# State sum moved wholly to GpSimd, general PSUM ring widened to four banks, and evacuations issued one step late

A Trainium2 kernel in raw Bass, reviewed for correctness before it was run.

## The reference

~~~python
import numpy as np
import jax
import jax.numpy as jnp
def _softmax(x, axis=-1):
    return jax.nn.softmax(x, axis=axis)
def _gelu(x):
    return jax.nn.gelu(x, approximate=True)
def _silu(x):
    return jax.nn.silu(x)
def _sigmoid(x):
    return jax.nn.sigmoid(x)
def _layernorm(x, axis=-1, eps=1e-05):
    m = jnp.mean(x, axis=axis, keepdims=True)
    v = jnp.var(x, axis=axis, keepdims=True)
    return (x - m) / jnp.sqrt(v + eps)
def _scatter_add(tgt, idx, src, axis=0):
    return tgt.at[idx].add(src)
def _segment_sum(src, seg, n):
    return jax.ops.segment_sum(src, seg, n)
kernel_name = 'mk_sandwich_d1_jaxref_r4_d6cbc8'
def setup_inputs(seed: int=0):
    np.random.seed(seed)
    _w = jnp.asarray
    def _L0_attn_setup():
        import jax, jax.numpy as jnp
        import numpy as np
        B, T, D, N, R = (2, 512, 256, 16, 64)
        key = jax.random.key(seed)
        ks = jax.random.split(key, 8)
        sc = 0.02
        return {'x': jax.random.normal(ks[0], (B, T, D), jnp.float32), 'W_in': jax.random.normal(ks[1], (2 * D, D), jnp.float32) * sc, 'conv_w': jax.random.normal(ks[2], (D, 3), jnp.float32) * sc, 'W_x': jax.random.normal(ks[3], (R + 2 * N, D), jnp.float32) * sc, 'W_dt': jax.random.normal(ks[4], (D, R), jnp.float32) * sc, 'b_dt': jnp.ones((D,), jnp.float32), 'A_log': jnp.full((D, N), -2.0, jnp.float32), 'D_param': jnp.ones((D,), jnp.float32), 'W_C': jax.random.normal(ks[5], (D, N), jnp.float32) * sc, 'W_out': jax.random.normal(ks[6], (D, D), jnp.float32) * sc}
    _L0_attn_in = _L0_attn_setup()
    def _L0_ffn_setup():
        import jax, jax.numpy as jnp
        import numpy as np
        TOP_K = 2
        key = jax.random.key(seed)
        ks = jax.random.split(key, 6)
        B, S, H, F, E = (4, 512, 256, 1024, 8)
        x = jax.random.normal(ks[0], (B, S, H), dtype=jnp.float32)
        gate_w = jax.random.normal(ks[1], (E, H), dtype=jnp.float32) * 0.02
        W1 = jax.random.normal(ks[2], (E, H, F), dtype=jnp.float32) * (1.0 / np.sqrt(H))
        b1 = jnp.zeros((E, F), dtype=jnp.float32)
        W2 = jax.random.normal(ks[3], (E, F, H), dtype=jnp.float32) * (1.0 / np.sqrt(F))
        b2 = jnp.zeros((E, H), dtype=jnp.float32)
        sW1 = jax.random.normal(ks[4], (H, F), dtype=jnp.float32) * (1.0 / np.sqrt(H))
        sb1 = jnp.zeros((F,), dtype=jnp.float32)
        sW2 = jax.random.normal(ks[5], (F, H), dtype=jnp.float32) * (1.0 / np.sqrt(F))
        sb2 = jnp.zeros((H,), dtype=jnp.float32)
        return {'x': x, 'gate_w': gate_w, 'W1': W1, 'b1': b1, 'W2': W2, 'b2': b2, 'sW1': sW1, 'sb1': sb1, 'sW2': sW2, 'sb2': sb2}
    _L0_ffn_in = _L0_ffn_setup()
    _d = {'L0_attn_x': _L0_attn_in['x'], 'L0_attn_W_in': _L0_attn_in['W_in'], 'L0_attn_conv_w': _L0_attn_in['conv_w'], 'L0_attn_W_x': _L0_attn_in['W_x'], 'L0_attn_W_dt': _L0_attn_in['W_dt'], 'L0_attn_b_dt': _L0_attn_in['b_dt'], 'L0_attn_A_log': _L0_attn_in['A_log'], 'L0_attn_D_param': _L0_attn_in['D_param'], 'L0_attn_W_C': _L0_attn_in['W_C'], 'L0_attn_W_out': _L0_attn_in['W_out'], 'L0_ffn_gate_w': _L0_ffn_in['gate_w'], 'L0_ffn_W1': _L0_ffn_in['W1'], 'L0_ffn_b1': _L0_ffn_in['b1'], 'L0_ffn_W2': _L0_ffn_in['W2'], 'L0_ffn_b2': _L0_ffn_in['b2'], 'L0_ffn_sW1': _L0_ffn_in['sW1'], 'L0_ffn_sb1': _L0_ffn_in['sb1'], 'L0_ffn_sW2': _L0_ffn_in['sW2'], 'L0_ffn_sb2': _L0_ffn_in['sb2']}
    _x0 = _d['L0_attn_x']
    _d['L0_attn_x'] = jax.random.normal(jax.random.fold_in(jax.random.key(seed), 1), (4, 1024, 256), dtype=_x0.dtype)
    del _x0
    return _d
def reference(L0_attn_x, L0_attn_W_in, L0_attn_conv_w, L0_attn_W_x, L0_attn_W_dt, L0_attn_b_dt, L0_attn_A_log, L0_attn_D_param, L0_attn_W_C, L0_attn_W_out, L0_ffn_gate_w, L0_ffn_W1, L0_ffn_b1, L0_ffn_W2, L0_ffn_b2, L0_ffn_sW1, L0_ffn_sb1, L0_ffn_sW2, L0_ffn_sb2):
    def _L0_attn_ref(x, W_in, conv_w, W_x, W_dt, b_dt, A_log, D_param, W_C, W_out):
        import jax, jax.numpy as jnp
        import numpy as np
        B, T, D, N, R = (2, 512, 256, 16, 64)
        xz = jnp.einsum('btd,ed->bte', x, W_in)
        xc, z = jnp.split(xz, 2, axis=-1)
        xp = jnp.pad(xc, ((0, 0), (1, 1), (0, 0)))
        xconv = xp[:, :-2] * conv_w[:, 0] + xp[:, 1:-1] * conv_w[:, 1] + xp[:, 2:] * conv_w[:, 2]
        xs = jax.nn.silu(xconv)
        x_dbl = jnp.einsum('btd,ed->bte', xs, W_x)
        dt_param = x_dbl[..., :R]
        Bp = x_dbl[..., R:R + N]
        Cp = x_dbl[..., R + N:]
        dt = jax.nn.softplus(dt_param @ W_dt.T + b_dt) + 1e-05
        A_disc = jnp.exp(-jnp.exp(A_log)[None, None] * dt[..., None])
        Bx = Bp[:, :, None, :] * dt[..., None] * xs[..., None]
        C = Cp @ W_C.T
        def step(s, inp):
            A_t, Bx_t = inp
            s = A_t * s + Bx_t
            return (s, s.sum(-1))
        s0 = jnp.zeros((x.shape[0], D, N), x.dtype)
        _, ssum = jax.lax.scan(step, s0, (A_disc.transpose(1, 0, 2, 3), Bx.transpose(1, 0, 2, 3)))
        ssum = ssum.transpose(1, 0, 2)
        y = C * ssum + D_param * xs
        return jnp.einsum('btd,ed->bte', y, W_out) * jax.nn.silu(z)
    def _L0_ffn_ref(x, gate_w, W1, b1, W2, b2, sW1, sb1, sW2, sb2):
        import jax, jax.numpy as jnp
        import numpy as np
        TOP_K = 2
        B, S, H = x.shape
        E = gate_w.shape[0]
        x_flat = x.reshape(-1, H)
        logits = x_flat @ gate_w.T
        probs = jax.nn.softmax(logits.astype(jnp.float32), axis=-1)
        top_w, sel = jax.lax.top_k(probs, TOP_K)
        top_w = top_w / jnp.sum(top_w, axis=-1, keepdims=True)
        combine = jnp.sum(jax.nn.one_hot(sel, E, dtype=top_w.dtype) * top_w[..., None], axis=1)
        combine = combine.astype(x.dtype)
        h = jax.nn.gelu(jnp.einsum('th,ehf->tef', x_flat, W1) + b1[None], approximate=False)
        y = jnp.einsum('tef,efh->teh', h, W2) + b2[None]
        out = jnp.einsum('teh,te->th', y, combine)
        sh = jax.nn.gelu(x_flat @ sW1 + sb1, approximate=False)
        out = out + sh @ sW2 + sb2
        return out.reshape(B, S, H)
    x = L0_attn_x
    x = x + _layernorm(_L0_attn_ref(_layernorm(x, axis=-1), L0_attn_W_in, L0_attn_conv_w, L0_attn_W_x, L0_attn_W_dt, L0_attn_b_dt, L0_attn_A_log, L0_attn_D_param, L0_attn_W_C, L0_attn_W_out), axis=-1)
    x = x + _layernorm(_L0_ffn_ref(_layernorm(x, axis=-1), L0_ffn_gate_w, L0_ffn_W1, L0_ffn_b1, L0_ffn_W2, L0_ffn_b2, L0_ffn_sW1, L0_ffn_sb1, L0_ffn_sW2, L0_ffn_sb2), axis=-1)
    return x
_drawn_inputs = setup_inputs
def setup_inputs(seed=0):
    import zlib
    import numpy as np
    out = dict(_drawn_inputs(seed))
    spreads = {'L0_attn_b_dt': (1.0, 0.6),
     'L0_attn_A_log': (-2.0, 0.6),
     'L0_attn_D_param': (1.0, 0.2),
     'L0_ffn_b1': (0.0, 0.1),
     'L0_ffn_b2': (0.0, 0.1),
     'L0_ffn_sb1': (0.0, 0.1),
     'L0_ffn_sb2': (0.0, 0.1)}
    factors = {'L0_attn_W_x': 50.436, 'L0_attn_W_dt': 64.0, 'L0_attn_W_C': 47.309}
    for name, (base, spread) in spreads.items():
        noise = np.random.default_rng([zlib.crc32(name.encode()), seed]).standard_normal(out[name].shape)
        drawn = base * np.exp(spread * noise) if base else spread * noise
        out[name] = jnp.asarray(drawn.astype(out[name].dtype))
    for name, factor in factors.items():
        out[name] = (out[name] * factor).astype(out[name].dtype)
    return out
~~~

## The kernel before

This version passed the check below.

Parts that the change does not touch are left out, as marked.

~~~python
import concourse.bass as bass
from concourse import mybir
from contextlib import ExitStack
T, D, F, E, NB, TB = 4096, 256, 1024, 8, 4, 1024
NTOK = T // 128
ROWS = 256
NTILE = (2 * T + E * (ROWS - 1)) // ROWS
NCOL = NTILE * ROWS // 128
CI, CT, CO, CM8, CTH, CTI, CMH, CEP, CP, CR, CV = 0, 128, 256, 384, 392, 408, 448, 456, 457, 458, 586
CW = 650
class Queues:
    ENGINES = ("tensor", "vector", "scalar", "gpsimd", "sync")
    def __init__(self, sem):
        self.items = {e: [] for e in self.ENGINES}
        self.sems = {e: sem("s_" + e) for e in self.ENGINES}
        self.count = {e: 0 for e in self.ENGINES}
    def op(self, engine, fn, *after):
        self.count[engine] += 1
        self.items[engine].append((fn, after, self.sems[engine], 1))
        return (self.sems[engine], self.count[engine], engine)
    def bare(self, engine, fn, *after):
        self.items[engine].append((fn, after, None, 0))
# ... lines 23 to 39 left out
class Ring:
    def __init__(self, bufs):
        self.bufs, self.free, self.at = bufs, [() for _ in bufs], -1
        self.held = set()
    def take(self):
        assert len(self.held) < len(self.bufs)
        self.at = (self.at + 1) % len(self.bufs)
# ... lines 47 to 49 left out
        return self.at, self.bufs[self.at], self.free[self.at]
    def give(self, i, *after):
        self.held.discard(i)
        self.free[i] = after
def build(nc, x, W_inT, conv_w, W_xT, W_dtT, b_dt, A_log, D_param, W_CT, W_outT, gate_wT,
          W1, b1, W2, b2, sW1, sb1, sW2, sb2, cst, sel, out):
    f32, bf16, i32, u32 = mybir.dt.float32, mybir.dt.bfloat16, mybir.dt.int32, mybir.dt.uint32
    ALU, ACT, AX = mybir.AluOpType, mybir.ActivationFunctionType, mybir.AxisListType
    x1_d = nc.dram_tensor("x1_d", [T, D], f32, kind="Internal").ap()
    xn_d = nc.dram_tensor("xn_d", [T, D], f32, kind="Internal").ap()
    sh_d = nc.dram_tensor("sh_d", [T, D], f32, kind="Internal").ap()
    z_d = nc.dram_tensor("z_d", [2 * T, D], f32, kind="Internal").ap()
    ctx = ExitStack()
    with ctx:
        def sb(name, shape, dt=f32):
            return ctx.enter_context(nc.sbuf_tensor(name, shape, dt))
        def sem(name):
            return ctx.enter_context(nc.semaphore(name))
        lanes = {}
        def lane(name):
            if name not in lanes:
                lanes[name] = Lane(sem("l_" + name))
            return lanes[name]
        q = Queues(sem)
        op, dma = q.op, q.dma
        C = sb("C", [128, CW])
        SEL = sb("SEL", [96, 16], bf16)
        ident, tri, ones = C[:, CI:CI + 128], C[:, CT:CT + 128], C[:, CO:CO + 128]
        iom8, thr, tidx = C[:, CM8:CM8 + 8], C[:, CTH:CTH + 16], C[:, CTI:CTI + NTILE]
        mhalf, eps, prow = C[:, CMH:CMH + 8], C[:, CEP:CEP + 1], C[:, CP:CP + 1]
        i128, vtok = C[:, CR:CR + 128], C[:, CV:CV + 64]
        wxz = sb("wxz", [128, 2, 512])
        wx = sb("wx", [128, 2, 176])
        wdc = sb("wdc", [80, 256])
        wout = sb("wout", [128, 2, 256])
        wg = sb("wg", [128, 2, 8])
# ... lines 86 to 90 left out
        s2 = sb("s2", [128, 8, D])
        sb1t = sb("sb1t", [128, 8])
        sb2t = sb("sb2t", [128, D])
        lg = sb("lg", [128, NTOK, 8])
# ... lines 95 to 102 left out
        ARENA = 45060
        arena = sb("arena", [128, ARENA])
        at = [0]
        def cut(n):
            at[0] += n
            assert at[0] <= ARENA, at[0]
            return arena[:, at[0] - n:at[0]]
        PSUM = ctx.enter_context(nc.psum_tensor("psum", [128, 8 * 512], f32))
        PS = [PSUM[:, 512 * i:512 * i + 512] for i in range(8)]
        def load(dst, src, name="w"):
            return dma("sync", lane(name), lambda e: e.dma_start(dst, src))
        def rows8(a):
            return a.rearrange("(j p) d -> p j d", p=128)
        ringN = Ring([cut(2048).rearrange("p (c t) -> p c t", c=2) for _ in range(2)])
        hT = cut(2048).rearrange("p (f t) -> p f t", f=8)
        ringO = Ring([cut(512).rearrange("p (j d) -> p j d", j=2) for _ in range(2)])
        kept = at[0]
        ringX1 = Ring([cut(512).rearrange("p (j d) -> p j d", j=2) for _ in range(2)])
        TA = cut(2052)
        TBb = cut(2048)
        xnb = TA[:, 0:2048].rearrange("p (j d) -> p j d", j=8)
        xcp = TA.rearrange("p (c t) -> p c t", c=2)
        btmp = [TA[0:96, 0:1024], TA[0:96, 1024:2048]]
        xnT = TBb.rearrange("p (c t) -> p c t", c=2)
        spt = xnT
        xs, dts = [[cut(2048).rearrange("p (c t) -> p c t", c=2) for _ in range(2)] for _ in range(2)]
        us = cut(2048).rearrange("p (c t) -> p c t", c=2)
        zsl = [cut(2048).rearrange("p (j d) -> p j d", j=8) for _ in range(2)]
        dcb = [cut(1024) for _ in range(2)]
        bst = [cut(512).bitcast(bf16) for _ in range(2)]
        ringA = Ring([cut(1024) for _ in range(4)])
        ringS = Ring([cut(1024) for _ in range(6)])
        PA, PB = cut(2048), cut(2048)
        yb = PA.rearrange("p (c t) -> p c t", c=2)
        gb = nb = PB.rearrange("p (j d) -> p j d", j=8)
        Cs = cut(1024)
        gen = Ring(PS[6:8])
        bbr = Ring([PSUM[:, 0:1024], PSUM[:, 1024:2048]])
        ssum = PSUM[:, 2048:3072]
        st = {"ln": 0, ("ln", 0): (), ("ln", 1): (), "TA": (), "TB": (), "PA": (), "PB": (), "hT": (), "Cs": (), "u": [(), ()]}
        R = {}
        x_t = {}
        def load_x(b):
            for h in range(4):
                x_t[b, h] = dma("sync", lane(f"x{h}"), lambda e, h=h: e.dma_start(
                    xnb[:, 2 * h:2 * h + 2, :], rows8(x[b])[:, 2 * h:2 * h + 2, :]), *st["TA"])
        load_x(0)
        load(C[:, :], cst)
        load(cw[:, :, :], conv_w.rearrange("(c p) k -> p c k", p=128))
        t_c = load(wxz[:, :, :], W_inT.rearrange("(c p) e -> p c e", p=128))
        z_wx = op("gpsimd", lambda e: e.memset(wx[:, :, :], 0.0))
        wxv = W_xT.rearrange("(c p) e -> p c e", p=128)
        pieces = [(0, 0, 64), (64, 80, 16)] + [(80 + 32 * g, 64, 16) for g in range(3)]
        for to, fr, n in pieces:
            t_wx = dma("sync", lane("wx"), lambda e, to=to, fr=fr, n=n: e.dma_start(
                wx[:, :, to:to + n], wxv[:, :, fr:fr + n]), z_wx)
        load(wdc[0:64, :], W_dtT, "v")
        load(wdc[64:80, :], W_CT, "v")
        load(bdt[:, :], b_dt, "v")
        load(nea[:, :, :], A_log.rearrange("(c p) n -> p c n", p=128), "v")
# ... lines 163 to 167 left out
        load(s2[:, :, :], sW2.rearrange("(c p) h -> p c h", p=128), "s")
        load(sb1t[:, :], sb1, "s")
        t_s = load(sb2t[:, :], sb2.unsqueeze(0).to_broadcast([128, D]), "s")
        def exp_ln():
            q.bare("scalar", lambda e: e.preload_act_table_set("natural_log_exp_and_others"))
        exp_ln()
        t_ea = op("scalar", lambda e: e.activation(nea[:, :, :], nea[:, :, :], ACT.Exp), t_v)
        t_nea = op("vector", lambda e: e.tensor_scalar(
            nea[:, :, :], nea[:, :, :], -1.0, None, ALU.mult), t_ea)
        def layernorm(src, dst, w, *ready, free=()):
            u = st["ln"] = (st["ln"] + 1) % 2
            stats, mv, rs, nm = stats2[u], mv2[u], rs2[u], nm2[u]
            for j in range(8):
                t = op("vector", lambda e, j=j: e.bn_stats(stats[:, j, :], src(j)), *ready[j])
            for j in range(8):
                t = op("vector", lambda e, j=j: e.bn_aggr(mv[:, j, :], stats[:, j, :]), t, *st["ln", u])
            t = op("vector", lambda e: e.tensor_scalar(rs[:, :], mv[:, :, 1], eps, None, ALU.add), t)
            t = op("gpsimd", lambda e: e.tensor_tensor(rs[:, :], rs[:, :], mhalf, ALU.pow), t)
            yield
            t = op("vector", lambda e: e.scalar_tensor_tensor(
                nm[:, :], mv[:, :, 0], -1.0, rs[:, :], ALU.mult, ALU.mult), t)
            for j in range(8):
                w.append(op("scalar", lambda e, j=j: e.activation(
                    dst(j), src(j), ACT.Identity, bias=nm[:, j:j + 1], scale=rs[:, j:j + 1]), t, *free))
            st["ln", u] = (w[-1],)
            yield
        def transposed(src, dst, after, free, w):
            for h in range(2):
                w.append([])
                for c in range(2):
                    i, ps, fr = gen.take()
                    for j in range(4):
                        t = op("tensor", lambda e, j=j, c=c, h=h, ps=ps: e.transpose(
                            ps[:, 128 * j:128 * j + 128], src(4 * h + j)[:, 128 * c:128 * c + 128],
                            ident), t_c, after[4 * h + j], *fr)
                    t = op("scalar", lambda e, c=c, h=h, ps=ps: e.copy(
                        dst[:, c, 512 * h:512 * h + 512], ps), t, *free)
                    gen.give(i, t)
                    w[h].append(t)
                    yield
        def prep_a(b):
            r = R[b] = {"xt": [], "a": []}
            w, xt, a = [], r["xt"], r["a"]
            yield from layernorm(lambda j: xnb[:, j, :], lambda j: xnb[:, j, :], w,
                                 *[(x_t[b, j // 2], t_c) for j in range(8)])
            yield from transposed(lambda j: xnb[:, j, :], xnT, w, st["TB"], xt)
            a += [op("gpsimd", lambda e: e.memset(xcp[:, :, 0:1], 0.0), xt[1][1]),
                  op("gpsimd", lambda e: e.memset(xcp[:, :, 1025:1026], 0.0), xt[1][1])]
            for c in range(2):
                for h in range(2):
                    i, ps, fr = gen.take()
                    for k in range(2):
                        t = op("tensor", lambda e, c=c, h=h, k=k, ps=ps: e.matmul(
                            ps, wxz[:, k, 128 * c:128 * c + 128],
                            xnT[:, k, 512 * h:512 * h + 512], start=k == 0, stop=k == 1), *xt[h], *fr)
                    t = op("scalar", lambda e, c=c, h=h, ps=ps: e.copy(
                        xcp[:, c, 1 + 512 * h:513 + 512 * h], ps), t, xt[1][1])
                    gen.give(i, t)
                    a.append(t)
                    yield
        def prep_b(b):
            p, r = b % 2, R[b]
            xt, a = r["xt"], r["a"]
            cv, txs = [], []
            def conv(c):
                t = op("vector", lambda e: e.tensor_scalar(
                    xs[p][:, c, :], xcp[:, c, 1:1025], cw[:, c, 1:2], None, ALU.mult), *a, *st.get(f"xs{p}", ()))
                t = op("vector", lambda e: e.scalar_tensor_tensor(
                    xs[p][:, c, :], xcp[:, c, 0:1024], cw[:, c, 0:1], xs[p][:, c, :], ALU.mult, ALU.add), t)
                cv.append(op("vector", lambda e: e.scalar_tensor_tensor(
                    xs[p][:, c, :], xcp[:, c, 2:1026], cw[:, c, 2:3], xs[p][:, c, :], ALU.mult, ALU.add), t))
            def gate():
                for g in range(4):
                    i, ps, fr = gen.take()
                    for j in range(2):
                        for k in range(2):
                            t = op("tensor", lambda e, g=g, j=j, k=k, ps=ps: e.matmul(
                                ps[:, 256 * j:256 * j + 256], xnT[:, k, 128 * (2 * g + j):128 * (2 * g + j) + 128],
                                wxz[:, k, 256:512], start=k == 0, stop=k == 1), *xt[1], *fr)
                    z = op("scalar", lambda e, g=g, ps=ps: e.copy(
                        zsl[p][:, 2 * g:2 * g + 2, :], ps), t, *st.get(f"zs{p}", ()))
                    gen.give(i, z)
                    if g % 2 == 0:
                        conv(g // 2)
                    yield
                st["TB"] = (t,)
                r["z"] = z
            yield from gate()
            for c in range(2):
                txs.append(op("scalar", lambda e, c=c: e.activation(
                    xs[p][:, c, :], xs[p][:, c, :], ACT.Silu), cv[c]))
            r["xs"] = txs[1]
# ... lines 260 to 262 left out
            for h in range(2):
                sl = slice(512 * h, 512 * h + 512)
                i, ps, fr = gen.take()
                for k in range(2):
                    t = op("tensor", lambda e, sl=sl, k=k, ps=ps: e.matmul(
                        ps[0:80, :], wx[:, k, 0:80], xs[p][:, k, sl],
                        start=k == 0, stop=k == 1), *txs, t_wx, *fr)
                t = op("scalar", lambda e, sl=sl, ps=ps: e.copy(
                    dcb[p][0:80, sl], ps[0:80, :]), t, *st.get(f"dc{p}", ()))
                tdc.append(t)
                gen.give(i, t)
                yield
            r["dc"] = tdc[1]
            v, m = [], []
            for h in range(2):
                sl = slice(512 * h, 512 * h + 512)
                for c in range(2):
                    i, ps, fr = gen.take()
                    t = op("tensor", lambda e, c=c, sl=sl, ps=ps: e.matmul(
                        ps, wdc[0:64, 128 * c:128 * c + 128], dcb[p][0:64, sl],
                        start=True, stop=True), tdc[h], t_v, *fr)
                    u = op("scalar", lambda e, c=c, sl=sl, ps=ps: e.activation(
                        dts[p][:, c, sl], ps, ACT.Relu, bias=bdt[:, c:c + 1]),
                        t, *st.get(f"dt{p}", ()))
                    t = op("scalar", lambda e, c=c, sl=sl, ps=ps: e.activation(
                        spt[:, c, sl], ps, ACT.Abs, bias=bdt[:, c:c + 1]), t, *st["TB"])
                    gen.give(i, u, t)
                    v.append(t)
                    m.append(u)
                yield
            t = op("scalar", lambda e: e.activation(spt, spt, ACT.Exp, scale=-1.0), *v)
            for h in range(2):
                sl = slice(512 * h, 512 * h + 512)
                i, ps, fr = gen.take()
                for k in range(2):
                    tm = op("tensor", lambda e, sl=sl, k=k, ps=ps: e.matmul(
                        ps[0:96, :], wx[:, k, 80:176], xs[p][:, k, sl],
                        start=k == 0, stop=k == 1), *fr)
                tm = op("scalar", lambda e, sl=sl, ps=ps: e.copy(btmp[0][:, sl], ps[0:96, :]), tm, *cv)
                gen.give(i, tm)
                tb.append(tm)
                yield
            t = op("scalar", lambda e: e.activation(spt, spt, ACT.Ln, bias=1.0), t)
            yield
            r["dt"] = op("vector", lambda e: e.scalar_tensor_tensor(
                dts[p], spt, 1e-5, dts[p], ALU.add, ALU.add), t, *m)
            st["TB"] = (r["dt"],)
            yield
            t = op("vector", lambda e: e.tensor_copy(bst[p][0:96, :], btmp[0]), *tb, *st.get(f"bst{p}", ()))
            t = op("vector", lambda e: e.tensor_tensor(btmp[1], btmp[0], bst[p][0:96, :], ALU.subtract), t)
            t1 = op("vector", lambda e: e.tensor_copy(bst[p][0:64, :], btmp[1][0:64, :]), t)
            t = op("vector", lambda e: e.tensor_tensor(
                btmp[0][0:32, :], btmp[1][0:32, :], bst[p][0:32, :], ALU.subtract), t1)
            r["bst"] = op("vector", lambda e: e.tensor_copy(bst[p][0:32, :], btmp[0][0:32, :]), t)
            st["TA"] = (r["bst"],)
            if b + 1 < NB:
                load_x(b + 1)
            yield
        GROUP = 4
        def scaled(b, c, engine):
            r, p = R[b], b % 2
            r["u", c] = op(engine, lambda e: e.tensor_tensor(
                us[:, c, :], dts[p][:, c, :], xs[p][:, c, :], ALU.mult), r["dt"], r["xs"], *st["u"][c])
        Y = []
        def yout():
            b, c, t_sum, t_cs = Y.pop()
            p, r = b % 2, R[b]
            t = op("vector", lambda e: e.tensor_tensor(yb[:, c, :], Cs, ssum, ALU.mult), t_sum, t_cs, *st["PA"])
            st["ssum"] = st["Cs"] = (t,)
            t = op("vector", lambda e: e.scalar_tensor_tensor(
                yb[:, c, :], xs[p][:, c, :], Dp[:, c:c + 1], yb[:, c, :], ALU.mult, ALU.add), t, r["xs"])
            if c == 1:
                r["y"] = t
                st[f"xs{p}"] = (t, r["u", 0], r["u", 1])
        AHEAD, LAG = 3, 2
        def main(b):
            p, r = b % 2, R[b]
            bb_of, a_of, due = {}, {}, []
            def spread(k):
                i, bb, fr = bbr.take()
                n = k % 16
                for h in range(2):
                    t = op("tensor", lambda e, h=h: e.matmul(
                        bb[:, 512 * h:512 * h + 512], SEL[:, n:n + 1].to_broadcast([96, 128]),
                        bst[p][0:96, 512 * h:512 * h + 512], start=True, stop=True), r["bst"], t_v, *fr)
                bb_of[k] = (i, bb, t)
                st[f"bst{p}"] = (t,)
            def decay(k):
                i, A, fr = ringA.take()
                c, n = k // 16, k % 16
                t = op("scalar", lambda e: e.activation(
                    A, dts[p][:, c, :], ACT.Exp, scale=nea[:, c, n:n + 1]), r["dt"], t_nea, *fr)
                a_of[k] = (i, A, t)
                st[f"dt{p}"] = (t, r["u", 0], r["u", 1]) if k == 31 else ()
            def add(S, n, i, t):
                for h in range(2):
                    t2 = op("tensor", lambda e, h=h: e.matmul(
                        ssum[:, 512 * h:512 * h + 512], ident, S[:, 512 * h:512 * h + 512],
                        start=n == GROUP - 1, stop=n == 15), t, *st.get("ssum", ()))
                ringS.give(i, t2)
                return t2
            spread(0)
            for k in range(AHEAD):
                decay(k)
            for k in range(32):
                c, n = k // 16, k % 16
                if k == 6:
                    scaled(b, 1, "gpsimd")
                if k + AHEAD < 32:
                    decay(k + AHEAD)
                if k < 31:
                    spread(k + 1)
                i, bb, t_b = bb_of[k]
                t = op("vector", lambda e, bb=bb, c=c: e.tensor_tensor(
                    bb, us[:, c, :], bb, ALU.mult), t_b, r["u", c])
                st["u"][c] = (t,)
                i_s, S, fs = ringS.take()
                ia, A, t_a = a_of[k]
                t_sc = op("vector", lambda e, A=A, bb=bb, S=S: e.tensor_tensor_scan(
                    S, A, bb, 0.0, ALU.mult, ALU.add), t_a, t, *fs)
                ringA.give(ia, t_sc)
                bbr.give(i, t_sc)
                if n == 4 and Y:
                    yout()
                if due and due[0][0] <= k:
                    t_sum = add(*due.pop(0)[1])
                    if not due and n == LAG - 1:
                        Y.append((b, c - 1, t_sum, t_cs))
                if n % GROUP == 0:
                    S0, i0, t_p = S, i_s, t_sc
                else:
                    t_p = op("gpsimd", lambda e, S=S, S0=S0: e.tensor_tensor(S0, S0, S, ALU.add), t_p, t_sc)
                    ringS.give(i_s, t_p)
                if n % GROUP == GROUP - 1:
                    due.append((k + LAG, (S0, n, i0, t_p)))
                if n == 6:
                    for h in range(2):
                        i2, ps, fr = gen.take()
                        sl = slice(512 * h, 512 * h + 512)
                        t = op("tensor", lambda e, c=c, sl=sl, ps=ps: e.matmul(
                            ps, wdc[64:80, 128 * c:128 * c + 128], dcb[p][64:80, sl],
                            start=True, stop=True), r["dc"], *fr)
                        t_cs = op("scalar", lambda e, sl=sl, ps=ps: e.copy(Cs[:, sl], ps), t, *st["Cs"])
                        gen.give(i2, t_cs)
                        st[f"dc{p}"] = (t,)
                yield
            while due:
                t_sum = add(*due.pop(0)[1])
            Y.append((b, 1, t_sum, t_cs))
        def post(b):
            p, r = b % 2, R[b]
            gt = []
            def gated(g, i, ps, t):
                t = op("vector", lambda e: e.tensor_tensor(
                    gb[:, 2 * g:2 * g + 2, :], zsl[p][:, 2 * g:2 * g + 2, :],
                    ps.rearrange("p (j d) -> p j d", j=2), ALU.mult), t, r["zs"], *st["PB"])
                gen.give(i, t)
                gt.extend([t, t])
            for g in range(4):
                i, ps, fr = gen.take()
                for j in range(2):
                    for k in range(2):
                        t = op("tensor", lambda e, g=g, j=j, k=k, ps=ps: e.matmul(
                            ps[:, 256 * j:256 * j + 256], yb[:, k, 128 * (2 * g + j):128 * (2 * g + j) + 128],
                            wout[:, k, :], start=k == 0, stop=k == 1), r["y"], *fr)
                st["PA"] = (t,)
                gated(g, i, ps, t)
                yield
            st[f"zs{p}"] = (gt[-1],)
            w = []
            yield from layernorm(lambda j: gb[:, j, :], lambda j: gb[:, j, :], w, *[(t,) for t in gt])
            ta = []
            for h in range(4):
                sl = slice(2 * h, 2 * h + 2)
                ix, X1, fx = ringX1.take()
                t_x = dma("sync", lane(f"X{ix}"), lambda e, X1=X1, sl=sl: e.dma_start(
                    X1, rows8(x[b])[:, sl, :]), *fx)
                ta.append(op("gpsimd", lambda e, sl=sl, X1=X1: e.tensor_tensor(
                    gb[:, sl, :], X1, gb[:, sl, :], ALU.add), w[2 * h + 1], t_x))
                ringX1.give(ix, ta[-1])
            o1 = dma("sync", lane("x1"), lambda e: e.dma_start(
                rows8(x1_d[TB * b:TB * (b + 1), :]), gb), ta[3])
            yield
            w = []
            yield from layernorm(lambda j: gb[:, j, :], lambda j: nb[:, j, :], w,
                                 *[(ta[j // 2],) for j in range(8)], free=(o1,))
            o2 = dma("sync", lane("xn"), lambda e: e.dma_start(
                rows8(xn_d[TB * b:TB * (b + 1), :]), nb), w[7])
            r["stored"] = (o1, o2)
            xt = []
            i_n, nT, fn = ringN.take()
            yield from transposed(lambda j: nb[:, j, :], nT, w, fn, xt)
            r["nT"] = (i_n, nT, xt)
            st["PB"] = (o2, xt[1][1])
            i, ps, fr = gen.take()
            for j in range(8):
                for k in range(2):
                    t = op("tensor", lambda e, j=j, k=k, ps=ps: e.matmul(
                        ps[:, 8 * j:8 * j + 8], nT[:, k, 128 * j:128 * j + 128], wg[:, k, :],
                        start=k == 0, stop=k == 1), *xt[j // 4], *fr)
            t = op("scalar", lambda e, ps=ps: e.copy(
                lg[:, 8 * b:8 * b + 8, :], ps[:, 0:64].rearrange("p (j e) -> p j e", j=8)), t)
            gen.give(i, t)
            r["lg"] = t
            yield
        def shared(b, direct=False):
            r = R[b]
            i_n, nT, nts = r["nT"]
            for g in range(4):
                xt = nts[g // 2]
                hw = []
                for f in range(0, 8, 2):
                    i, ps, fr = gen.take()
                    for a in range(2):
                        for k in range(2):
                            t = op("tensor", lambda e, f=f + a, a=a, k=k, g=g, ps=ps: e.matmul(
                                ps[:, 256 * a:256 * a + 256], s1[:, k, 128 * f:128 * f + 128],
                                nT[:, k, 256 * g:256 * g + 256], start=k == 0, stop=k == 1), t_s, *xt, *fr)
                    if g == 3 and f == 6:
                        ringN.give(i_n, t, r["lg"])
                    for a in range(2):
                        t = op("scalar", lambda e, f=f + a, a=a, ps=ps: e.activation(
                            hT[:, f, :], ps[:, 256 * a:256 * a + 256], ACT.Gelu if direct else ACT.Identity,
                            bias=sb1t[:, f:f + 1]), t, *st["hT"])
                        hw.append(t)
                    gen.give(i, t)
                    yield
                if not direct:
                    hw = [op("scalar", lambda e: e.activation(hT, hT, ACT.Gelu), t)] * 8
                    exp_ln()
                    yield
                    yield
                i, ps, fr = gen.take()
                for j in range(2):
                    for f in range(8):
                        t = op("tensor", lambda e, j=j, f=f, ps=ps: e.matmul(
                            ps[:, 256 * j:256 * j + 256], hT[:, f, 128 * j:128 * j + 128], s2[:, f, :],
                            start=f == 0, stop=f == 7), hw[f], *fr)
                        if f % 4 == 3:
                            yield
                st["hT"] = (t,)
                io, O, fo = ringO.take()
                for j in range(2):
                    t2 = op("vector", lambda e, j=j, ps=ps, O=O: e.tensor_tensor(
                        O[:, j, :], sb2t[:, :], ps[:, 256 * j:256 * j + 256], ALU.add), t, t_s, *fo)
                gen.give(i, t2)
                o = dma("sync", lane(f"sh{io}"), lambda e, g=g, O=O: e.dma_start(
                    rows8(sh_d[TB * b + 256 * g:TB * b + 256 * g + 256, :]), O), t2)
                ringO.give(io, o)
                r.setdefault("sh", []).append(o)
        def chain(*gens):
            for g in gens:
                yield from g
        def part(side, n):
            for _ in range(n):
                next(side, None)
        def experts():
            for b in range(NB - 1):
                while "lg" not in R.get(b, ()):
                    yield
                yield from shared(b)
        beside = experts()
        YAT = 5
        NPB, NPOST = 14, 15
        QUOTA = [0, 1, 1, 2]
        for _ in chain(prep_a(0), prep_b(0)):
            pass
        scaled(0, 0, "vector")
        for b in range(NB):
            early = prep_a(b + 1) if b + 1 < NB else iter(())
            late, total = [], 0
            if b:
                late.append(post(b - 1))
                total += NPOST
            if b + 1 < NB:
                late.append(prep_b(b + 1))
                total += NPB
            late = chain(*late)
            done = 0
            for k, _ in enumerate(main(b)):
                if k < YAT:
                    part(early, 2)
                else:
                    part(early, 99)
                    want = min(total, -(-total * (k + 1 - YAT) // (30 - YAT)))
                    part(late, want - done)
                    done = want
                part(beside, QUOTA[b])
            part(late, 99)
            if b + 1 < NB:
                scaled(b + 1, 0, "vector")
        yout()
        for _ in post(NB - 1):
            part(beside, 1)
        for _ in beside:
            pass
        last = [(q.sems[e], q.count[e], e) for e in q.ENGINES if q.count[e]]
        for b in range(NB):
            last += list(R[b]["stored"])
        fill = shared(NB - 1, direct=True)
        def filler(n):
            for _ in range(n):
                next(fill, None)
        at[0] = kept
        oh_at = at[0]
        OHp = cut(2 * 4096).rearrange("p (n m) -> p n m", m=128)
        OHq = cut(2 * 32 * NCOL).rearrange("p (n m) -> p n m", m=NCOL)
        rb = cut(256 * 12)
        at3 = [0]
        def r3(n=256):
            at3[0] += n
            return rb[:, at3[0] - n:at3[0]]
        def v3(a):
            return a.rearrange("p (j e) -> p j e", e=8)
        def over_e(a):
            return a.unsqueeze(2).to_broadcast([128, NTOK, 8])
        def over_j(a):
            return a.unsqueeze(1).to_broadcast([128, NTOK, 8])
        pr, oh1, oh2, eq, M, pre, tot, inc = (r3() for _ in range(8))
        mx, z, ix, m1, m2, cnt = (r3(32) for _ in range(6))
# ... lines 583 to 589 left out
        def dve(fn, *after):
            return op("vector", fn, *after)
        t = dve(lambda e: e.reduce_max(mx, lg[:, :, :], axis=AX.X), *last)
        t = dve(lambda e: e.tensor_tensor(v3(pr), lg[:, :, :], over_e(mx), ALU.subtract), t)
        t = op("scalar", lambda e: e.activation(pr, pr, ACT.Exp), t)
        t = dve(lambda e: e.reduce_sum(z, v3(pr), axis=AX.X), t)
        t = dve(lambda e: e.reciprocal(z, z), t)
        t = dve(lambda e: e.tensor_tensor(v3(pr), v3(pr), over_e(z), ALU.mult), t)
        def best(oh, m, t):
            t = dve(lambda e: e.reduce_max(m, v3(pr), axis=AX.X), t)
            t = dve(lambda e: e.tensor_tensor(v3(eq), v3(pr), over_e(m), ALU.is_equal), t)
            t = dve(lambda e: e.tensor_tensor(v3(eq), v3(eq), over_j(iom8), ALU.mult), t)
            t = dve(lambda e: e.tensor_reduce(ix, v3(eq), axis=AX.X, op=ALU.min), t)
            return dve(lambda e: e.tensor_tensor(v3(oh), over_e(ix), over_j(iom8), ALU.is_equal), t)
        t = best(oh1, m1, t)
        t = dve(lambda e: e.scalar_tensor_tensor(pr, oh1, -2.0, pr, ALU.mult, ALU.add), t)
        t = best(oh2, m2, t)
        t_m = dve(lambda e: e.tensor_tensor(M, oh1, oh2, ALU.add), t)
        filler(5)
        op("tensor", lambda e: e.matmul(PS[0][:, 0:256], tri, M, start=True, stop=True), t_m, *last)
        t = op("tensor", lambda e: e.matmul(PS[1][:, 0:256], ones, M, start=True, stop=True), t_m)
        t = dve(lambda e: e.tensor_copy(tot, PS[1][:, 0:256]), t)
        dve(lambda e: e.tensor_copy(pre, PS[0][:, 0:256]))
        for x8 in range(8):
            t2 = dve(lambda e, x8=x8: e.tensor_tensor_scan(
                v3(inc)[:, :, x8], ones[:, 0:NTOK], v3(tot)[:, :, x8], 0.0, ALU.mult, ALU.add), t)
        t = dve(lambda e: e.tensor_copy(cnt[:, 0:8], v3(inc)[:, NTOK - 1, :]), t2)
        nt3 = ntb.rearrange("p (e i) -> p e i", i=16)
        t = dve(lambda e: e.tensor_tensor(nt3, cnt[:, 0:8].unsqueeze(2).to_broadcast([128, 8, 16]),
                                          thr.unsqueeze(1).to_broadcast([128, 8, 16]), ALU.is_gt), t)
        t = dve(lambda e: e.reduce_sum(nt, nt3, axis=AX.X), t)
        t_te = dve(lambda e: e.tensor_tensor_scan(te, ones[:, 0:8], nt, 0.0, ALU.mult, ALU.add), t)
        te3 = te8.rearrange("p (i e) -> p i e", e=8)
        t8 = dve(lambda e: e.tensor_tensor(te3, tidx.unsqueeze(2).to_broadcast([128, NTILE, 8]),
                                           te.unsqueeze(1).to_broadcast([128, NTILE, 8]), ALU.is_ge), t_te)
        t = dve(lambda e: e.tensor_tensor(ts, te, nt, ALU.subtract), t_te)
        t8 = dve(lambda e: e.reduce_sum(texf, te3, axis=AX.X), t8)
        t = dve(lambda e: e.tensor_scalar(bs, ts, float(ROWS), None, ALU.mult), t)
        t_ex = dve(lambda e: e.tensor_scalar(texp[:, :], texf, 7.0, None, ALU.min), t8)
        t2 = dve(lambda e: e.tensor_tensor(pre, pre, inc, ALU.add), t2)
        t2 = dve(lambda e: e.tensor_tensor(pre, pre, tot, ALU.subtract), t2)
        t = dve(lambda e: e.tensor_tensor(v3(pre), v3(pre), over_j(bs), ALU.add), t, t2)
        for k, oh in enumerate((oh1, oh2)):
            t1 = dve(lambda e, oh=oh: e.tensor_tensor(oh, oh, pre, ALU.mult), t)
            t1 = dve(lambda e, k=k, oh=oh: e.reduce_sum(posf[:, 32 * k:32 * k + 32], v3(oh), axis=AX.X), t1)
        t = dve(lambda e: e.tensor_copy(posi, posf), t1)
# ... lines 636 to 640 left out
        TAB = PS[2][:, 0:NCOL]
# ... lines 642 to 667 left out
        NW = 2
# ... lines 669 to 838 left out
        def _(eng):
            q.play("sync", eng)
            for ln in lanes.values():
                eng.wait_ge(ln.sem, ln.count)
def kernel(**inputs):
    import numpy as np
# ... lines 845 to 882 left out
    aps = {n: nc.dram_tensor(n, v.shape, mb.dt.from_np(v.dtype), kind="ExternalInput").ap()
           for n, v in arrays.items()}
    out = nc.dram_tensor("out", (NB, TB, D), mb.dt.float32, kind="ExternalOutput").ap()
# ... lines 886 to 889 left out
~~~

## The change

The sixteen scan states of each channel half are now summed entirely on GpSimd into the first state's buffer, which replaces the identity matmuls that accumulated into `ssum`. The two PSUM banks this frees go to `gen`, which grows from two banks to four, and the space of `Cs` becomes a seventh `ringS` buffer. With more banks, `transposed`, `post` and `shared` issue the next matmul group before evacuating the previous one, so TensorE and the evacuating engines overlap. `yout` becomes a generator that computes the C projection straight into a `gen` bank and multiplies it with the summed state in two halves.

~~~diff
--- before.py
+++ after.py
@@ -130,17 +130,15 @@
         zsl = [cut(2048).rearrange("p (j d) -> p j d", j=8) for _ in range(2)]
         dcb = [cut(1024) for _ in range(2)]
         bst = [cut(512).bitcast(bf16) for _ in range(2)]
         ringA = Ring([cut(1024) for _ in range(4)])
-        ringS = Ring([cut(1024) for _ in range(6)])
+        ringS = Ring([cut(1024) for _ in range(7)])
         PA, PB = cut(2048), cut(2048)
         yb = PA.rearrange("p (c t) -> p c t", c=2)
         gb = nb = PB.rearrange("p (j d) -> p j d", j=8)
-        Cs = cut(1024)
-        gen = Ring(PS[6:8])
+        gen = Ring(PS[4:8])
         bbr = Ring([PSUM[:, 0:1024], PSUM[:, 1024:2048]])
-        ssum = PSUM[:, 2048:3072]
-        st = {"ln": 0, ("ln", 0): (), ("ln", 1): (), "TA": (), "TB": (), "PA": (), "PB": (), "hT": (), "Cs": (), "u": [(), ()]}
+        st = {"ln": 0, ("ln", 0): (), ("ln", 1): (), "TA": (), "TB": (), "PA": (), "PB": (), "hT": (), "u": [(), ()]}
         R = {}
         x_t = {}
         def load_x(b):
             for h in range(4):
@@ -191,21 +189,27 @@
                     dst(j), src(j), ACT.Identity, bias=nm[:, j:j + 1], scale=rs[:, j:j + 1]), t, *free))
             st["ln", u] = (w[-1],)
             yield
         def transposed(src, dst, after, free, w):
+            def out(i, ps, h, c, t):
+                t = op("scalar", lambda e: e.copy(dst[:, c, 512 * h:512 * h + 512], ps), t, *free)
+                gen.give(i, t)
+                w[h].append(t)
+            held = None
             for h in range(2):
                 w.append([])
                 for c in range(2):
                     i, ps, fr = gen.take()
                     for j in range(4):
                         t = op("tensor", lambda e, j=j, c=c, h=h, ps=ps: e.transpose(
                             ps[:, 128 * j:128 * j + 128], src(4 * h + j)[:, 128 * c:128 * c + 128],
                             ident), t_c, after[4 * h + j], *fr)
-                    t = op("scalar", lambda e, c=c, h=h, ps=ps: e.copy(
-                        dst[:, c, 512 * h:512 * h + 512], ps), t, *free)
-                    gen.give(i, t)
-                    w[h].append(t)
+                    if held:
+                        out(*held)
+                    held = (i, ps, h, c, t)
                     yield
+            out(*held)
+            yield
         def prep_a(b):
             r = R[b] = {"xt": [], "a": []}
             w, xt, a = [], r["xt"], r["a"]
             yield from layernorm(lambda j: xnb[:, j, :], lambda j: xnb[:, j, :], w,
@@ -317,28 +321,39 @@
             st["TA"] = (r["bst"],)
             if b + 1 < NB:
                 load_x(b + 1)
             yield
-        GROUP = 4
         def scaled(b, c, engine):
             r, p = R[b], b % 2
             r["u", c] = op(engine, lambda e: e.tensor_tensor(
                 us[:, c, :], dts[p][:, c, :], xs[p][:, c, :], ALU.mult), r["dt"], r["xs"], *st["u"][c])
         Y = []
         def yout():
-            b, c, t_sum, t_cs = Y.pop()
+            if not Y:
+                return
+            b, c, i_s, S0, t_sum = Y.pop()
             p, r = b % 2, R[b]
-            t = op("vector", lambda e: e.tensor_tensor(yb[:, c, :], Cs, ssum, ALU.mult), t_sum, t_cs, *st["PA"])
-            st["ssum"] = st["Cs"] = (t,)
+            for h in range(2):
+                sl = slice(512 * h, 512 * h + 512)
+                i, ps, fr = gen.take()
+                tc = op("tensor", lambda e, sl=sl, ps=ps: e.matmul(
+                    ps, wdc[64:80, 128 * c:128 * c + 128], dcb[p][64:80, sl],
+                    start=True, stop=True), r["dc"], *fr)
+                yield
+                t = op("vector", lambda e, sl=sl, ps=ps: e.tensor_tensor(
+                    yb[:, c, sl], S0[:, sl], ps, ALU.mult), t_sum, tc, *st["PA"])
+                gen.give(i, t)
+            ringS.give(i_s, t)
+            st[f"dc{p}"] = (tc,)
             t = op("vector", lambda e: e.scalar_tensor_tensor(
                 yb[:, c, :], xs[p][:, c, :], Dp[:, c:c + 1], yb[:, c, :], ALU.mult, ALU.add), t, r["xs"])
             if c == 1:
                 r["y"] = t
                 st[f"xs{p}"] = (t, r["u", 0], r["u", 1])
-        AHEAD, LAG = 3, 2
+        AHEAD, YOUT = 3, 2
         def main(b):
             p, r = b % 2, R[b]
-            bb_of, a_of, due = {}, {}, []
+            bb_of, a_of = {}, {}
             def spread(k):
                 i, bb, fr = bbr.take()
                 n = k % 16
                 for h in range(2):
@@ -353,15 +368,8 @@
                 t = op("scalar", lambda e: e.activation(
                     A, dts[p][:, c, :], ACT.Exp, scale=nea[:, c, n:n + 1]), r["dt"], t_nea, *fr)
                 a_of[k] = (i, A, t)
                 st[f"dt{p}"] = (t, r["u", 0], r["u", 1]) if k == 31 else ()
-            def add(S, n, i, t):
-                for h in range(2):
-                    t2 = op("tensor", lambda e, h=h: e.matmul(
-                        ssum[:, 512 * h:512 * h + 512], ident, S[:, 512 * h:512 * h + 512],
-                        start=n == GROUP - 1, stop=n == 15), t, *st.get("ssum", ()))
-                ringS.give(i, t2)
-                return t2
             spread(0)
             for k in range(AHEAD):
                 decay(k)
             for k in range(32):
@@ -381,35 +389,20 @@
                 t_sc = op("vector", lambda e, A=A, bb=bb, S=S: e.tensor_tensor_scan(
                     S, A, bb, 0.0, ALU.mult, ALU.add), t_a, t, *fs)
                 ringA.give(ia, t_sc)
                 bbr.give(i, t_sc)
-                if n == 4 and Y:
-                    yout()
-                if due and due[0][0] <= k:
-                    t_sum = add(*due.pop(0)[1])
-                    if not due and n == LAG - 1:
-                        Y.append((b, c - 1, t_sum, t_cs))
-                if n % GROUP == 0:
+                if n == 0:
                     S0, i0, t_p = S, i_s, t_sc
                 else:
                     t_p = op("gpsimd", lambda e, S=S, S0=S0: e.tensor_tensor(S0, S0, S, ALU.add), t_p, t_sc)
                     ringS.give(i_s, t_p)
-                if n % GROUP == GROUP - 1:
-                    due.append((k + LAG, (S0, n, i0, t_p)))
-                if n == 6:
-                    for h in range(2):
-                        i2, ps, fr = gen.take()
-                        sl = slice(512 * h, 512 * h + 512)
-                        t = op("tensor", lambda e, c=c, sl=sl, ps=ps: e.matmul(
-                            ps, wdc[64:80, 128 * c:128 * c + 128], dcb[p][64:80, sl],
-                            start=True, stop=True), r["dc"], *fr)
-                        t_cs = op("scalar", lambda e, sl=sl, ps=ps: e.copy(Cs[:, sl], ps), t, *st["Cs"])
-                        gen.give(i2, t_cs)
-                        st[f"dc{p}"] = (t,)
+                if n == 15:
+                    Y.append((b, c, i0, S0, t_p))
+                if n == YOUT:
+                    ending = yout()
+                if n >= YOUT:
+                    next(ending, None)
                 yield
-            while due:
-                t_sum = add(*due.pop(0)[1])
-            Y.append((b, 1, t_sum, t_cs))
         def post(b):
             p, r = b % 2, R[b]
             gt = []
             def gated(g, i, ps, t):
@@ -417,18 +410,22 @@
                     gb[:, 2 * g:2 * g + 2, :], zsl[p][:, 2 * g:2 * g + 2, :],
                     ps.rearrange("p (j d) -> p j d", j=2), ALU.mult), t, r["zs"], *st["PB"])
                 gen.give(i, t)
                 gt.extend([t, t])
+            held = None
             for g in range(4):
                 i, ps, fr = gen.take()
                 for j in range(2):
                     for k in range(2):
                         t = op("tensor", lambda e, g=g, j=j, k=k, ps=ps: e.matmul(
                             ps[:, 256 * j:256 * j + 256], yb[:, k, 128 * (2 * g + j):128 * (2 * g + j) + 128],
                             wout[:, k, :], start=k == 0, stop=k == 1), r["y"], *fr)
                 st["PA"] = (t,)
-                gated(g, i, ps, t)
+                if held:
+                    gated(*held)
+                held = (g, i, ps, t)
                 yield
+            gated(*held)
             st[f"zs{p}"] = (gt[-1],)
             w = []
             yield from layernorm(lambda j: gb[:, j, :], lambda j: gb[:, j, :], w, *[(t,) for t in gt])
             ta = []
@@ -470,8 +467,16 @@
             i_n, nT, nts = r["nT"]
             for g in range(4):
                 xt = nts[g // 2]
                 hw = []
+                def out(f, i, ps, t):
+                    for a in range(2):
+                        t = op("scalar", lambda e, a=a: e.activation(
+                            hT[:, f + a, :], ps[:, 256 * a:256 * a + 256], ACT.Gelu if direct else ACT.Identity,
+                            bias=sb1t[:, f + a:f + a + 1]), t, *st["hT"])
+                        hw.append(t)
+                    gen.give(i, t)
+                held = None
                 for f in range(0, 8, 2):
                     i, ps, fr = gen.take()
                     for a in range(2):
                         for k in range(2):
@@ -479,17 +484,15 @@
                                 ps[:, 256 * a:256 * a + 256], s1[:, k, 128 * f:128 * f + 128],
                                 nT[:, k, 256 * g:256 * g + 256], start=k == 0, stop=k == 1), t_s, *xt, *fr)
                     if g == 3 and f == 6:
                         ringN.give(i_n, t, r["lg"])
-                    for a in range(2):
-                        t = op("scalar", lambda e, f=f + a, a=a, ps=ps: e.activation(
-                            hT[:, f, :], ps[:, 256 * a:256 * a + 256], ACT.Gelu if direct else ACT.Identity,
-                            bias=sb1t[:, f:f + 1]), t, *st["hT"])
-                        hw.append(t)
-                    gen.give(i, t)
+                    if held:
+                        out(*held)
+                    held = (f, i, ps, t)
                     yield
+                out(*held)
                 if not direct:
-                    hw = [op("scalar", lambda e: e.activation(hT, hT, ACT.Gelu), t)] * 8
+                    hw = [op("scalar", lambda e: e.activation(hT, hT, ACT.Gelu), hw[7])] * 8
                     exp_ln()
                     yield
                     yield
                 i, ps, fr = gen.take()
@@ -550,9 +553,10 @@
                 part(beside, QUOTA[b])
             part(late, 99)
             if b + 1 < NB:
                 scaled(b + 1, 0, "vector")
-        yout()
+        for _ in yout():
+            pass
         for _ in post(NB - 1):
             part(beside, 1)
         for _ in beside:
             pass
~~~

## The check

The check is the build for the chip, then a run in the instruction-level simulator with its race detector on. The run must end, and the outputs must be finite and agree with the reference within bounds. The ways it can end:

A. it passes
B. a data race: two accesses to the same memory (SBUF, PSUM or DRAM) that nothing orders, a PSUM bank conflict among them
C. a semaphore race: a wait that different increments can meet, or an increment or clear that is not ordered with a wait and can change what the wait sees
D. deadlock or hang: instructions wait on each other for ever, whether the build finds the cycle, the simulator stops, or the run times out
E. NaN or inf turns up in an output or on the way
F. wrong values: finite, but they differ from the reference by more than the check allows
G. a read of memory that was never written or still holds another tile's data, or an access out of bounds
H. the build refuses the kernel: no space, an operand or instruction that the hardware rules do not allow, or a check of the builder such as low-precision accumulation
I. the chip stops the program with an error

## The review, before the run

**Order and deadlock.** Every `op` waits only on tokens that already exist when it is recorded. Recording order is therefore a valid order for all the queues, and late evacuation cannot close a cycle. The build-time risk is `assert len(self.held) < len(self.bufs)` in `Ring.take`.

**Banks held in `gen`.** At a yield, `early` or `late` holds at most one bank, `yout` one and `beside` one. `early` is drained at `k == 5` by `part(early, 99)` before `late` starts. The generator being stepped may take a second bank while it still holds its first. The worst case is three held before a take and four after, which exactly fits `Ring(PS[4:8])`. `prep_b` and the `lg` part of `post` give each bank back before yielding.

**`ringS`.** At most the current `S`, the live `S0` and one pending `S0` in `Y` are held, out of seven. An ordinary `S` returns with `t_p`, the GpSimd add that read it. `S0` returns with the second-half vector multiply, which follows the first half in vector order. The next scan waits on `fs`.

**`yout` timing.** For `(b, 0)` it runs at k = 18, 19, 20. For `(b, 1)` it runs at k = 2, 3, 4 of `main(b + 1)`. `post(b)` starts at k = 5, so `r["y"]` exists. Before `yb` is written for the next block, `post` has issued its four `wout` groups: by k = 18 at least nine steps have run, even with `total = 15`. `*st["PA"]` therefore names the last reader. On the first pass `Y` is empty and the generator returns at once. After the last block, `for _ in yout(): pass` drains it.

**`dcb`, `xs`.** `st[f"dc{p}"] = (tc,)` is set by k = 4, before `prep_b` reuses that parity. `t_sum` is now a GpSimd token, but the multiply also waits on `tc`. `tc` is a TensorE token later than the `wx` matmuls, so the `conv` overwrite of `xs[p]` stays ordered after them.

**Closures.** The new `out` helpers bind `i, ps, h, c, f, t` as arguments. `hw` is read through the enclosing scope but filled in order 0 to 7 within each `g`. The Gelu waits on `hw[7]`. In `transposed`, the held item of h = 0 is appended to `w[0]` because `h` is passed. The local name `out` does not rebind the output tensor. `sl` and `ps` in `yout` are default arguments.

**`post`.** `gated(*held)` runs before `gt[-1]` is read, so `gt` has eight entries and `st["zs"]` names the last one.

**Schedule counts.** `transposed` has one more yield, so `NPOST` is short by about one step. `part(late, 99)` absorbs that. Without `direct`, `shared` keeps ten yields per `g`, forty per block. `shared(0)` starts near k = 17 of `main(1)` and frees its `ringN` buffer near k = 19 of `main(2)`. That is well before `post(2)` takes one.

**Space and operands.** The arena is unchanged: +1024 for `ringS`, −1024 for `Cs`. `bbr` uses banks 0–3 and `gen` uses 4–7. The multiply has one PSUM input, `ps`, and one SBUF input, `S0`. GpSimd touches only SBUF. Each bank group begins with `start` true.

**Numerics.** The sum of sixteen fp32 states is done in fp32 by serial adds. No precision is lost that matters.

**Least trusted place.** `fill = shared(NB - 1, direct=True)` still draws from `gen` during routing, so it now also occupies banks 4 and 5. The visible routing uses `PS[0]`, `PS[1]` and `PS[2]`, which is safe. The expert code is not shown and is unchanged. If it takes `PS[4]` or `PS[5]` beside the filler, or without waiting for its evacuations, that is a race on a bank. Nothing visible shows such a use, but no visible line closes it.

Chances: A 0.64, B 0.20, C 0.01, D 0.03, E 0.01, F 0.05, G 0.02, H 0.03, I 0.01.

Forecast: A

## The result

The version passed the check.

## Which parts matter

Each of these was run through the same check:

- the change without its part at lines 134 to 142 (from `ringS = Ring([cut(1024) for _ in range(6)])`) of the kernel before: was refused by the build ("AssertionError:  /   line 523, in part: next(side, None) /   line 219, in prep_a: yield from transposed(lambda j: xnb[:, j, :], xnT, w, st["TB"], xt)")

## Why

**Four banks in `gen`.** Late evacuation means a generator may yield while it still holds a bank. `transposed`, the `wout` loop of `post`, the `f` loop of `shared` and the new `yout` all do this, and each holds at most one bank at a yield. `assert len(self.held) < len(self.bufs)` is the guard.

The run without the lines that set the rings decides this point. With `gen` back at two banks, the build stopped with an `AssertionError` at `line 219, in prep_a`, inside `transposed`. The innermost frame is not printed, but a count leads to the same place.

- In `main(1)`, trip k = 0 spends its two `early` steps on the layernorm.
- Trip k = 1 makes two transpose steps, after which one bank is held.
- At k = 2 `yout` takes the second bank. The next transpose step then finds both held.

Four is also an exact fit in the version that passed. `"lg"` of block 0 is recorded at k = 17 of `main(1)`, where `want` is 16 after 14 at k = 16. `shared(0)` therefore takes step 15 at k = 31 and step 17 at k = 1 of `main(2)`, where it takes the output bank for its second `g`. At k = 2 `yout` takes a third bank, and the next transpose step takes the fourth before it gives one back. By this count three banks would be refused (not run).

**Banks 4 and 5.** These were `ssum`. The change removes `add`, `due` and the old product, so no visible code before the routing uses these banks except through `gen`. `*fr` makes each new matmul wait for the last reader of its bank, and `gen.give` is called only after that reader is recorded.

**The summed state.** The GpSimd adds form one chain through `t_p, t_sc`. The product waits for the last add and for the matmul: `yb[:, c, sl], S0[:, sl], ps, ALU.mult), t_sum, tc, *st["PA"])`. Without `t_sum`, VectorE could read `S0` while GpSimd still adds to it (not run). `ringS.give(i_s, t)` comes after the second half.

The sum now lies in SBUF, so the product can read the C projection straight from PSUM. The Trainium skill's PSUM page says a VectorE instruction may take one tensor from PSUM, and a second is read as zeros. Keeping `ssum` while dropping the `Cs` copy would have broken that rule (not run).

**Time of `yout`.** With `YOUT` at 2, its three steps fall at n = 2, 3 and 4. For c = 1, `r["y"]`, `st[f"xs{p}"]` and `st[f"dc{p}"]` are all set by k = 4 of the next block. `post` starts at k = 5, and `prep_b` only after it. With `YOUT = 4` it would end at k = 6, and `post` would look for `r["y"]` too early (not run).

**Late-bound names.** The helpers take `i, ps, h, c, f, t` as arguments, so the saved lambdas keep their own values. `hw[7]` replaces `t` before the joint Gelu, because the outer `t` is now a matmul token and no longer names the last evacuation.

**Not settled.** `ringS` holds at most three buffers at once by count, so the seventh buffer is room for overlap. No run isolates it. The expert code after the routing is left out, so its PSUM use beside `filler` is covered only by the pass itself.

## On a chip

The pass does not show that ScalarE's tables keep `Exp`, `Ln`, `Silu` and `Gelu` inside the bounds on a chip, where the Trainium skill's ScalarE page gives `exp` a budget of 400 ULP. It also does not show that the change pays: the code now makes 15 serial GpSimd adds per half where it made 12, and nothing shown times them.

## The review in hindsight

The forecast was right, and the step that the removal run bears out was the count of held banks: "The worst case is three held before a take and four after, which exactly fits". The run without the ring lines was refused in `transposed`, as such a count predicts for two banks. The review stopped at a bound. Tracing `shared(0)` to k = 2 of `main(2)` would have shown that the four banks are really reached.

One statement is wrong, though harmless: "`NPOST` is short by about one step". `post` now yields 4 + 2 + 1 + 2 + 5 + 1 = 15 times, which equals `NPOST`. The old version yielded 14 times, so the extra yield in `transposed` closed a gap.

The weight on B came from the expert code, which is left out, and the review said that no visible line closed that doubt.

## What to carry to other kernels

When evacuation is moved one step later, count the banks each generator holds at its yield, add one for the generator being stepped, and compare the total with the ring at the trip where all of them meet. The deeper ring and the late evacuation belong together: here the same code with the old rings was refused by the build. When a copy from PSUM to SBUF is dropped, check that the VectorE instruction that used it still has at most one PSUM tensor input.
